# A change to a kernel

A Trainium2 kernel in raw Bass. Each change is traced through the code before it is run; then its result is given, and at the end why.

## The inputs

From the reference program:

~~~python
kernel_name = 'mk_gnn_resnorm_d1_gnn_r8_6d634c'
_drawn_inputs = setup_inputs
def setup_inputs(seed: int=0):
    np.random.seed(seed)
    _w = jnp.asarray
    def _rec_inputs():
        import jax
        import jax.numpy as jnp
        _gk = jax.random.key(seed)
        x = -0.000202 + 1 * jax.random.normal(jax.random.fold_in(_gk, 1), (12500, 64), jnp.float32)
        src = jax.random.randint(jax.random.fold_in(_gk, 2), (400000,), 0, 12500, jnp.int32)
        dst = jnp.minimum((12500 * jax.random.uniform(jax.random.fold_in(_gk, 3), (400000,)) ** 2.0).astype(jnp.int32), 99999)
        _o = jnp.argsort(dst, stable=True)
        src = src[_o]
        dst = dst[_o]
        edge_attr_64 = -8.47137e-05 + 0.99988 * jax.random.normal(jax.random.fold_in(_gk, 11), (400000, 64), jnp.float32)
        return (x, src, dst, edge_attr_64)
    x, src, dst, edge_attr_64 = _rec_inputs()
    def _L0_gnn_setup():
        import jax, jax.numpy as jnp
        import numpy as np
        D = 64
        N_ATOMS = 12500
        N_BONDS = 187500
        def _gated_mlp(x, W1, b1, W2, b2, G1, g1, G2, g2):
            h = jax.nn.silu(x @ W1 + b1)
            h = jax.nn.silu(h @ W2 + b2)
            g = jax.nn.silu(x @ G1 + g1)
            g = jax.nn.sigmoid(g @ G2 + g2)
            return h * g
        key = jax.random.key(seed)
        ks = jax.random.split(key, 8)
        s = 1.0 / np.sqrt(D)
        return {'atom_features': jax.random.normal(ks[0], (N_ATOMS, D), jnp.float32), 'bond_features': jax.random.normal(ks[1], (N_BONDS, D), jnp.float32), 'W1': jax.random.normal(ks[2], (D, D), jnp.float32) * s, 'b1': jnp.zeros((D,), jnp.float32), 'W2': jax.random.normal(ks[3], (D, D), jnp.float32) * s, 'b2': jnp.zeros((D,), jnp.float32), 'G1': jax.random.normal(ks[4], (D, D), jnp.float32) * s, 'g1': jnp.zeros((D,), jnp.float32), 'G2': jax.random.normal(ks[5], (D, D), jnp.float32) * s, 'g2': jnp.zeros((D,), jnp.float32), 'bond_atom_indices': jax.random.randint(ks[6], (N_BONDS, 2), 0, N_ATOMS, jnp.int32)}
    _L0_gnn_all = _L0_gnn_setup()
    _L0_gnn_in = {k: v for k, v in _L0_gnn_all.items() if k in ('W1', 'b1', 'W2', 'b2', 'G1', 'g1', 'G2', 'g2')}
    del _L0_gnn_all
    return {'x': x, 'src': src, 'dst': dst, 'edge_attr_64': edge_attr_64, 'L0_gnn_W1': _L0_gnn_in['W1'], 'L0_gnn_b1': _L0_gnn_in['b1'], 'L0_gnn_W2': _L0_gnn_in['W2'], 'L0_gnn_b2': _L0_gnn_in['b2'], 'L0_gnn_G1': _L0_gnn_in['G1'], 'L0_gnn_g1': _L0_gnn_in['g1'], 'L0_gnn_G2': _L0_gnn_in['G2'], 'L0_gnn_g2': _L0_gnn_in['g2']}
def setup_inputs(seed=0):
    import zlib
    import numpy as np
    out = dict(_drawn_inputs(seed))
    spreads = {'L0_gnn_b1': (0.0, 0.1),
     'L0_gnn_b2': (0.0, 0.1),
     'L0_gnn_g1': (0.0, 0.327),
     'L0_gnn_g2': (0.0, 0.1)}
    factors = {}
    for name, (base, spread) in spreads.items():
        noise = np.random.default_rng([zlib.crc32(name.encode()), seed]).standard_normal(out[name].shape)
        drawn = base * np.exp(spread * noise) if base else spread * noise
        out[name] = jnp.asarray(drawn.astype(out[name].dtype))
    for name, factor in factors.items():
        out[name] = (out[name] * factor).astype(out[name].dtype)
    return out
~~~

## The kernel

This version passes the check below.

~~~python
import numpy as np
import concourse.bass as bass
from concourse import mybir
from contextlib import ExitStack
P = 128
D = 64
NODES = 12500
EDGES = 400000
TILE = 128
TILES = 4
HALF = TILE * TILES
CHUNK = 2 * HALF
BODY = 4
CHUNKS = -(-EDGES // (CHUNK * BODY)) * BODY
HALVES = 2 * CHUNKS
WINDOW = 48
BLOCKS = -(-NODES // P)
NODES_PAD = BLOCKS * P
SUM_COLS = -(-NODES_PAD // WINDOW) * WINDOW
LEAD = 2
SLOTS = 4
ZEROS = SUM_COLS // 3, SUM_COLS * 2 // 3
WINDOWS = SUM_COLS // WINDOW
LAST_BASE = SUM_COLS - WINDOW
FINAL = 7
FINALS = BLOCKS // FINAL
DIRECT = 2
EPS = 1e-5
assert (FINAL + 1) * D <= HALF
assert FINALS * FINAL == BLOCKS and CHUNKS % BODY == 0 and CHUNKS <= HALF
assert BLOCKS == CHUNKS // BODY
def build(nc, x_nodes, x_edges, dst_firsts, dst_tiles, first_weights, second_weights, b_first, b_second, out):
    fp32, bf16, i32 = mybir.dt.float32, mybir.dt.bfloat16, mybir.dt.int32
    ALU, ACT, AX = mybir.AluOpType, mybir.ActivationFunctionType, mybir.AxisListType
    def exists(c):
        return not isinstance(c, int) or 0 <= c < CHUNKS
    def wait(eng, sem, value):
        if not isinstance(value, int) or value > 0:
            eng.wait_ge(sem, value)
    def pipeline(eng, step):
        for s in range(-LEAD, BODY):
            step(0, s)
        with eng.Fori(1, CHUNKS // BODY - 1) as j:
            for s in range(BODY):
                step(j, s)
        for s in range(BODY + LEAD):
            step(CHUNKS // BODY - 1, s)
    with ExitStack() as ctx:
        def sb(name, shape, dt=fp32):
            return ctx.enter_context(nc.sbuf_tensor(name, shape, dt))
        def ps(name, shape):
            return ctx.enter_context(nc.psum_tensor(name, shape, fp32))
        def sem(name):
            return ctx.enter_context(nc.semaphore(name))
        w1g1 = sb("w1g1", [P, P])
        w2g2 = sb("w2g2", [P, D])
        b1g1 = sb("b1g1", [P, 1])
        bias_in = sb("bias_in", [P, D])
        bias_two = sb("bias_two", [P, 2, D])
        bias_rest = sb("bias_rest", [P, 2, D])
        bias_mid = sb("bias_mid", [P, D], bf16)
        bias_rows = sb("bias_rows", [P, D], bf16)
        bias_ones = sb("bias_ones", [P, D], bf16)
        warm_rows = sb("warm_rows", [P, P], bf16)
        iota = sb("iota", [P, WINDOW])
        fold = sb("fold", [P, D])
        x_in = [sb(f"x_in{s}", [P, HALF]) for s in range(SLOTS)]
        hidden = [sb(f"hidden{s}", [P, 2, HALF]) for s in range(2)]
        silu = [sb(f"silu{s}", [P, 2 * TILES, D]) for s in range(2)]
        gate = [sb(f"gate{s}", [P, 2 * TILES, D]) for s in range(2)]
        msg = [sb(f"msg{s}", [P, 2 * TILES, D]) for s in range(2)]
        onehot = [sb(f"onehot{s}", [P, 2 * TILES, WINDOW]) for s in range(2)]
        dst_t = sb("dst_t", [P, CHUNKS, 2 * TILES], i32)
        dst_first = sb("dst_first", [P, CHUNKS], i32)
        base = sb("base", [P, CHUNKS])
        dst_starts = sb("dst_starts", [1, 2, CHUNKS], i32)
        starts = sb("starts", [1, 2, CHUNKS], i32)
        rel_ends = sb("rel_ends", [P, 2, CHUNKS])
        above = sb("above", [P, CHUNKS])
        outside = sb("outside", [P, HALF], bf16)
        chunk_outside = sb("chunk_outside", [1, CHUNKS], i32)
        most_outside = sb("most_outside", [1, 1], i32)
        rel = sb("rel", [P, CHUNKS, 2 * TILES])
        target = sb("target", [P, 1, 2 * TILES])
        staged = [sb(f"staged{s}", [P, 2, WINDOW]) for s in range(2)]
        sums = sb("sums", [P, SUM_COLS])
        x_t = sb("x_t", [D, P])
        fours = sb("fours", [D, 1])
        y = sb("y", [P, BLOCKS, D])
        sq = [sb(f"sq{s}", [P, FINAL, D]) for s in range(2)]
        stat = sb("stat", [P, 3, BLOCKS])
        eps = sb("eps", [P, 1])
        warm = sb("warm", [1, 1])
        p_first = [ps(f"p_first{s}", [P, 2, HALF]) for s in range(2)]
        p_second = [ps(f"p_second{s}", [P, 2, 2 * TILES, D]) for s in range(2)]
        w1_in, w2_in, b1_in, b2_in = sem("w1_in"), sem("w2_in"), sem("b1_in"), sem("b2_in")
        x_loaded = [sem(f"x_loaded{s}") for s in range(SLOTS)]
        dst_t_in = [sem(f"dst_t_in{k}") for k in range(2)]
        firsts_in, base_ready, starts_ready = sem("firsts_in"), sem("base_ready"), sem("starts_ready")
        fours_ready, x_t_in, x_scaled, x_added = sem("fours_ready"), sem("x_t_in"), sem("x_scaled"), sem("x_added")
        eps_ready = sem("eps_ready")
        iota_ready, consts = sem("iota_ready"), sem("consts")
        warm_rows_ready, bias_ones_ready, bias_step = sem("warm_rows_ready"), sem("bias_ones_ready"), sem("bias_step")
        first_begun, second_begun, seg_begun = sem("first_begun"), sem("second_begun"), sem("seg_begun")
        sums_zero = sem("sums_zero")
        rel_ready, rel_ended = sem("rel_ready"), sem("rel_ended")
        outside_step, outside_counted = sem("outside_step"), sem("outside_counted")
        chunk_outside_ready, most_ready = sem("chunk_outside_ready"), sem("most_ready")
        first_done, hidden_ready = sem("first_done"), sem("hidden_ready")
        second_done, silu_ready, gate_ready = sem("second_done"), sem("silu_ready"), sem("gate_ready")
        onehot_ready, msg_ready = sem("onehot_ready"), sem("msg_ready")
        biased, bias_two_in, second_warm = sem("biased"), sem("bias_two_in"), sem("second_warm")
        w_biased = sem("sweep_biased")
        seg_done, sums_staged, sums_added = sem("seg_done"), sem("sums_staged"), sem("sums_added")
        w_x, w_first = sem("sweep_x"), sem("sweep_first")
        w_hidden, w_second, w_silu, w_gate = sem("sweep_hidden"), sem("sweep_second"), sem("sweep_silu"), sem("sweep_gate")
        w_msg, w_half = sem("sweep_msg"), sem("sweep_half")
        w_target, w_onehot, w_seg, w_added = sem("sweep_target"), sem("sweep_onehot"), sem("sweep_seg"), sem("sweep_added")
        swept = sem("swept")
        fold_done, y_copied = sem("fold_done"), sem("y_copied")
        squared, summed, std_ready, rstd_ready = sem("squared"), sem("summed"), sem("std_ready"), sem("rstd_ready")
        normed, direct_normed = sem("normed"), sem("direct_normed")
        stored = sem("stored")
        def folded(f):
            banks = [p[:, o, :, :].rearrange("p t d -> p (t d)") for p in p_second for o in range(2)]
            banks += [p[:, o, :] for p in p_first for o in range(2)]
            return banks[f % 8][:, 0:FINAL * D]
        def is_direct(f):
            return f % DIRECT == 1
        def directs(f):
            return sum(is_direct(g) for g in range(f + 1))
        def copies(f):
            return f + 1 - directs(f)
        def sweep(eng, chunk_work, sems, before=None, after=None, settle=None):
            eng.wait_ge(most_ready, 1)
            most = eng.value_load(most_outside[0:1, 0:1])
            with eng.If(most > 0):
                if before:
                    before()
                eng.wait_ge(chunk_outside_ready, 1)
                with eng.Fori(0, CHUNKS) as c:
                    wide = eng.value_load(chunk_outside[0:1, bass.ds(c, 1)])
                    with eng.If(wide > 0):
                        chunk_work(c)
                    with eng.Else():
                        settle(c) if settle else eng.drain()
                        for sem, by in sems:
                            eng.sem_inc(sem, by)
                if after:
                    after()
        def norm(eng, f, source, normed):
            cols = slice(f * FINAL, (f + 1) * FINAL)
            eng.tensor_tensor(y[:, cols, :], source,
                              stat[:, 2, cols].rearrange("p (b o) -> p b o", o=1).broadcast_to([P, FINAL, D]),
                              ALU.mult).then_inc(normed, 1)
        block = ctx.enter_context(nc.Block())
        @block.sync
        def _(sp):
            def load_x(j, s):
                sp.dma_start(x_in[s][:, :], x_edges[:, bass.ds(j * SLOTS + s, 1), :].rearrange("p a n -> p (a n)"))\
                  .then_inc(x_loaded[s], 16)
            def load_dst_t(k):
                part = slice(0, BODY) if k == 0 else slice(BODY, CHUNKS)
                sp.dma_start(dst_t[:, part, :], dst_tiles[:, part, :]).then_inc(dst_t_in[k], 16)
            def load_nodes(b):
                sp.dma_start(x_t[:, :], x_nodes[:, bass.ds(b, 1), :].rearrange("d a n -> d (a n)")).then_inc(x_t_in, 16)
            load_x(0, 0)
            for h in range(2):
                sp.dma_start(dst_first[D * h:D * h + D, :], dst_firsts[h:h + 1].rearrange("o c -> (o c)")
                             .partition_broadcast(D)).then_inc(firsts_in, 16)
            sp.dma_start(dst_starts[:, :, :].rearrange("p h c -> p (h c)"), dst_firsts.rearrange("(o h) c -> o (h c)", o=1))\
              .then_inc(firsts_in, 16)
            load_x(0, 1)
            load_dst_t(0)
            load_x(0, 2)
            load_x(0, 3)
            for s in range(SLOTS):
                sp.wait_ge(first_done, s + 1)
                load_x(1, s)
                if s == 0:
                    load_dst_t(1)
            for s in range(SLOTS):
                sp.wait_ge(first_done, s + 1 + SLOTS)
                load_x(2, s)
            load_nodes(0)
            with sp.Fori(3, CHUNKS // SLOTS) as j:
                for s in range(SLOTS):
                    sp.wait_ge(first_done, j * SLOTS + (s + 1 - SLOTS))
                    load_x(j, s)
                sp.wait_ge(x_added, j - 2)
                load_nodes(j - 2)
            for b in range(BLOCKS - 2, BLOCKS):
                sp.wait_ge(x_added, b)
                load_nodes(b)
            def chunk_work(c):
                sp.wait_ge(w_added, c * WINDOWS + 1)
                sp.dma_start(x_in[0][:, :], x_edges[:, bass.ds(c, 1), :].rearrange("p a n -> p (a n)"))\
                  .then_inc(w_x, 16)
            def before():
                sp.wait_ge(sums_added, HALVES)
                sp.sem_inc(w_x, 16)
            sweep(sp, chunk_work, [(w_x, 16)], before, settle=lambda c: sp.wait_ge(w_x, c * 16 + 16))
            for f in range(FINALS):
                if is_direct(f):
                    sp.wait_ge(direct_normed, directs(f))
                else:
                    sp.wait_ge(normed, copies(f))
                sp.dma_start(out[:, f * FINAL:(f + 1) * FINAL, :], y[:, f * FINAL:(f + 1) * FINAL, :])\
                  .then_inc(stored, 16)
            sp.wait_ge(stored, 16 * FINALS)
        @block.gpsimd
        def _(pool):
            pool.memset(warm_rows[:, :], 1.0).then_inc(warm_rows_ready, 1)
            pool.memset(bias_ones[:, :], 0.0).then_inc(bias_ones_ready, 1)
            pool.wait_ge(bias_ones_ready, 1)
            for k, rows in enumerate((slice(0, 1), slice(32, 34), slice(D, D + 1), slice(D + 32, D + 34))):
                pool.memset(bias_ones[rows, :], 1.0).then_inc(bias_ones_ready, 1)
                pool.wait_ge(bias_ones_ready, k + 2)
            pool.memset(fours[:, :], 4.0).then_inc(fours_ready, 1)
            pool.memset(eps[:, :], 4 * EPS).then_inc(eps_ready, 1)
            pool.iota(iota[:, :], [[1, WINDOW]], base=0, channel_multiplier=0,
                      allow_small_or_imprecise_dtypes=True).then_inc(iota_ready, 1)
            pool.memset(sums[:, ZEROS[0]:ZEROS[1]], 0.0).then_inc(sums_zero, 1)
            pool.wait_ge(b2_in, 32)
            pool.tensor_copy(bias_rows[:, :], bias_in[:, :]).then_inc(bias_step, 1)
            pool.wait_ge(bias_step, 1)
            pool.tensor_tensor(bias_rest[:, 0, :], bias_in[:, :], bias_rows[:, :], ALU.subtract).then_inc(bias_step, 1)
            pool.wait_ge(bias_step, 2)
            pool.tensor_copy(bias_mid[:, :], bias_rest[:, 0, :]).then_inc(bias_step, 1)
            pool.wait_ge(bias_step, 3)
            pool.tensor_tensor(bias_rest[:, 1, :], bias_rest[:, 0, :], bias_mid[:, :], ALU.subtract).then_inc(bias_step, 1)
            pool.wait_ge(bias_step, 4)
            for h in range(2):
                k = D * h + 32
                pool.tensor_copy(bias_rows[k:k + 32, :], bias_rest[k:k + 32, 1, :]).then_inc(bias_step, 1)
                pool.wait_ge(bias_step, 5 + 2 * h)
                pool.tensor_copy(bias_rows[k:k + 1, :], bias_mid[k:k + 1, :]).then_inc(bias_step, 1)
                pool.wait_ge(bias_step, 6 + 2 * h)
            pool.memset(sums[:, ZEROS[1]:], 0.0).then_inc(sums_zero, 1)
            def window_starts(c):
                return nc.values_load_multi_w_load_instructions(
                    starts[0:1, :, bass.ds(c, 1)].rearrange("p h o -> p (h o)"), engines=[mybir.EngineType.Pool],
                    min_val=0, max_val=LAST_BASE,
                    skip_runtime_bounds_check_because="bases() clamps every start on the chip")[1]
            def add_nodes(b):
                pool.wait_ge(x_t_in, b * 16 + 16)
                pool.tensor_tensor(x_t[:, :], x_t[:, :], fours[:, :].broadcast_to([D, P]), ALU.mult).then_inc(x_scaled, 1)
                cols = bass.ds(b * P, P)
                pool.wait_ge(x_scaled, b + 1)
                pool.wait_ge(sums_added, b * (2 * BODY) + 4)
                pool.tensor_tensor(sums[0:D, cols], sums[0:D, cols], x_t[:, :], ALU.add).then_inc(x_added, 1)
            def add(b, s):
                c = b * BODY + s
                at = window_starts(c)
                pool.wait_ge(sums_staged, c + 1)
                for h in range(2):
                    if s == 2 and h == 0:
                        pool.wait_ge(x_added, b + 1)
                    wait(pool, sums_added, c * 2 + h)
                    pool.tensor_tensor(sums[:, bass.ds(at[h], WINDOW)], sums[:, bass.ds(at[h], WINDOW)],
                                       staged[s % 2][:, h, :], ALU.add).then_inc(sums_added, 1)
                if s == 1:
                    add_nodes(b)
            pool.wait_ge(sums_zero, 3)
            pool.wait_ge(fours_ready, 1)
            pool.wait_ge(starts_ready, 1)
            for s in range(BODY):
                add(0, s)
            with pool.Fori(1, CHUNKS // BODY) as j:
                for s in range(BODY):
                    add(j, s)
            pool.memset(fold[:, :], -1 / D).then_inc(consts, 1)
            pool.wait_ge(consts, 1)
            for h in range(2):
                pool.affine_select(out=fold[:, :], in_=fold[:, :], compare_op=ALU.not_equal, fill=1 - 1 / D,
                                   base=-D * h, pattern=[[-1, D]], channel_multiplier=1).then_inc(consts, 1)
                pool.wait_ge(consts, 2 + h)
            for f in range(FINALS):
                if not is_direct(f):
                    pool.wait_ge(rstd_ready, f + 1)
                    pool.wait_ge(y_copied, copies(f))
                    norm(pool, f, y[:, f * FINAL:(f + 1) * FINAL, :], normed)
        @block.scalar
        def _(act):
            act.dma_start(w1g1[:, :], first_weights).then_inc(w1_in, 16)
            act.dma_start(b1g1[:, :], b_first).then_inc(b1_in, 16)
            for h in range(2):
                act.dma_start(bias_in[D * h:D * h + D, :], b_second[h:h + 1].rearrange("o n -> (o n)")
                              .partition_broadcast(D)).then_inc(b2_in, 16)
            act.dma_start(bias_two[:, :, :].rearrange("p k d -> p (k d)"), b_second.rearrange("k d -> (k d)")
                          .partition_broadcast(P)).then_inc(bias_two_in, 16)
            act.wait_ge(warm_rows_ready, 1)
            act.activation(warm[:, :], warm_rows[0:1, 0:1], ACT.Silu)
            act.dma_start(w2g2[:, :], second_weights).then_inc(w2_in, 16)
            def first(s, hidden_ready):
                act.activation(hidden[s % 2][:, :, :], p_first[s % 2][:, :, :], ACT.Silu, bias=b1g1[:, 0:1])\
                   .then_inc(hidden_ready, 1)
            def second(s, silu_ready, gate_ready):
                act.activation(silu[s % 2][:, :, :], p_second[s % 2][:, 0, :, :], ACT.Silu).then_inc(silu_ready, 1)
                act.activation(gate[s % 2][:, :, :], p_second[s % 2][:, 1, :, :], ACT.Tanh, scale=0.5).then_inc(gate_ready, 1)
            def step(j, s):
                c = j * BODY + s
                if exists(c):
                    act.wait_ge(second_done, c + 1)
                    wait(act, msg_ready, c - 1)
                    second(s, silu_ready, gate_ready)
                if exists(c + 2):
                    if isinstance(j, int) and c == -2:
                        act.wait_ge(b1_in, 16)
                    act.wait_ge(first_done, c + 3)
                    first(s + 2, hidden_ready)
            pipeline(act, step)
            def chunk_work(c):
                act.wait_ge(w_first, c + 1)
                first(0, w_hidden)
                act.wait_ge(w_second, c + 1)
                second(0, w_silu, w_gate)
            sweep(act, chunk_work, [(w_hidden, 1), (w_silu, 1), (w_gate, 1)])
            act.activation(warm[:, :], warm_rows[0:1, 0:1], ACT.Sqrt)
            act.wait_ge(eps_ready, 1)
            for f in range(FINALS + 1):
                if f < FINALS:
                    act.wait_ge(fold_done, f + 1)
                    if f >= 2:
                        act.wait_ge(summed, f - 1)
                    act.activation(sq[f % 2][:, :, :].rearrange("p b d -> p (b d)"), folded(f), ACT.Square, scale=0.125)\
                       .then_inc(squared, 1)
                    if not is_direct(f):
                        act.activation(y[:, f * FINAL:(f + 1) * FINAL, :].rearrange("p b d -> p (b d)"), folded(f), ACT.Copy)\
                           .then_inc(y_copied, 1)
                if f:
                    cols = slice((f - 1) * FINAL, f * FINAL)
                    act.wait_ge(summed, f)
                    act.activation(stat[:, 1, cols], stat[:, 0, cols], ACT.Sqrt, bias=eps[:, 0:1]).then_inc(std_ready, 1)
        @block.vector
        def _(dve):
            def hot(s, relative, onehot_ready):
                dve.tensor_tensor(onehot[s % 2][:, :, :],
                                  iota[:, :].rearrange("p (o w) -> p o w", o=1).broadcast_to([P, 2 * TILES, WINDOW]),
                                  relative.rearrange("p h (i o) -> p (h i) o", o=1)
                                  .broadcast_to([P, 2 * TILES, WINDOW]),
                                  ALU.is_equal).then_inc(onehot_ready, 1)
            def message(s, msg_ready):
                dve.scalar_tensor_tensor(msg[s % 2][:, :, :], gate[s % 2][:, :, :], 1.0, silu[s % 2][:, :, :],
                                         ALU.add, ALU.mult).then_inc(msg_ready, 1)
            def preset(biased):
                dve.tensor_copy(p_second[0][:, :, :, :], bias_two[:, :, :].rearrange("p k (o d) -> p k o d", o=1)
                                .broadcast_to([P, 2, 2 * TILES, D])).then_inc(biased, 1)
            def gated(c, s):
                dve.wait_ge(silu_ready, c + 1)
                dve.wait_ge(gate_ready, c + 1)
                message(s, msg_ready)
            def step(j, s):
                c = j * BODY + s
                if isinstance(j, int) and c == -2:
                    dve.memset(sums[:, 0:ZEROS[0]], 0.0).then_inc(sums_zero, 1)
                    dve.wait_ge(bias_two_in, 16)
                    dve.wait_ge(second_warm, 1)
                    preset(biased)
                    bases()
                    dve.wait_ge(dst_t_in[0], 16)
                    dve.wait_ge(base_ready, 1)
                    relative(0)
                    dve.wait_ge(iota_ready, 1)
                if exists(c) and s % 2 == 0:
                    gated(c, s)
                if exists(c - 1):
                    dve.wait_ge(seg_done, c)
                    wait(dve, sums_added, c * 2 - 4)
                    dve.tensor_copy(staged[(s - 1) % 2][:, :, :], p_first[(s - 1) % 2][:, :, 0:WINDOW])\
                       .then_inc(sums_staged, 1)
                if exists(c) and s % 2 == 1:
                    gated(c, s)
                if s % 2 == 0 and exists(c) and exists(c + 2):
                    preset(biased)
                if s == 3 and exists(c + 1):
                    if isinstance(j, int) and j == 0:
                        dve.wait_ge(dst_t_in[1], 16)
                    relative(j + 1)
                if exists(c + 1):
                    if s == 3 or isinstance(j, int) and c == -1:
                        dve.wait_ge(rel_ready, j + 1 + (s + 1) // BODY)
                    hot(s + 1, rel[:, bass.ds(c + 1, 1), :], onehot_ready)
                if exists(c) and s == 0:
                    rel_extremes(j)
                if isinstance(j, int) and c == CHUNKS - 3:
                    flag_outside()
                if isinstance(j, int) and c == CHUNKS - 1:
                    most()
            def relative(j):
                chunks = bass.ds(j * BODY, BODY)
                dve.tensor_tensor(rel[:, chunks, :], dst_t[:, chunks, :],
                                  base[:, chunks].rearrange("p (c o) -> p c o", o=1).broadcast_to([P, BODY, 2 * TILES]),
                                  ALU.subtract).then_inc(rel_ready, 1)
            def bases():
                dve.wait_ge(firsts_in, 48)
                dve.tensor_scalar(base[:, :], dst_first[:, :], 0.0, float(LAST_BASE), ALU.max, ALU.min)\
                   .then_inc(base_ready, 1)
                dve.tensor_scalar(starts[:, :, :], dst_starts[:, :, :], 0.0, float(LAST_BASE), ALU.max, ALU.min)\
                   .then_inc(starts_ready, 1)
            def rel_extremes(j):
                chunks = bass.ds(j * BODY, BODY)
                dve.tensor_reduce(rel_ends[:, 0, chunks], rel[:, chunks, :], AX.X, ALU.max).then_inc(rel_ended, 1)
                dve.tensor_reduce(rel_ends[:, 1, chunks], rel[:, chunks, :], AX.X, ALU.min).then_inc(rel_ended, 1)
            def flag_outside():
                dve.wait_ge(rel_ended, 2 * (CHUNKS // BODY))
                dve.tensor_scalar(above[:, :], rel_ends[:, 0, :], float(WINDOW - 1), None, ALU.is_gt)\
                   .then_inc(outside_step, 1)
                dve.wait_ge(outside_step, 1)
                dve.memset(outside[:, CHUNKS:], 0.0).then_inc(outside_step, 1)
                dve.scalar_tensor_tensor(outside[:, 0:CHUNKS], rel_ends[:, 1, :], 0.0, above[:, :], ALU.is_lt, ALU.add)\
                   .then_inc(outside_step, 1)
            def most():
                dve.wait_ge(outside_counted, 1)
                dve.tensor_copy(chunk_outside[:, :], p_second[0][0:1, 0, :, :].rearrange("p t d -> p (t d)")[:, 0:CHUNKS]).then_inc(chunk_outside_ready, 1)
                dve.tensor_reduce(most_outside[:, :], p_second[0][0:1, 0, :, :].rearrange("p t d -> p (t d)")[:, 0:CHUNKS], AX.X, ALU.max).then_inc(most_ready, 1)
            pipeline(dve, step)
            def chunk_work(c):
                chunk = bass.ds(c, 1)
                dve.wait_ge(w_target, c * (3 + WINDOWS) + 1)
                dve.tensor_scalar(target[:, :, :], rel[:, chunk, :], float(WINDOW), float(1 << 20),
                                  ALU.is_lt, ALU.mult).then_inc(w_target, 1)
                dve.wait_ge(w_target, c * (3 + WINDOWS) + 2)
                dve.scalar_tensor_tensor(target[:, :, :], rel[:, chunk, :], 0.0, target[:, :, :],
                                         ALU.is_ge, ALU.mult).then_inc(w_target, 1)
                dve.wait_ge(w_target, c * (3 + WINDOWS) + 3)
                dve.tensor_tensor(target[:, :, :], target[:, :, :], dst_t[:, chunk, :], ALU.add).then_inc(w_target, 1)
                dve.wait_ge(w_silu, c + 1)
                dve.wait_ge(w_gate, c + 1)
                preset(w_biased)
                message(0, w_msg)
                with dve.Fori(0, WINDOWS) as w:
                    n = c * WINDOWS + w
                    dve.wait_ge(w_target, c * (3 + WINDOWS) + w + 4)
                    hot(0, target[:, :, :], w_onehot)
                    dve.wait_ge(w_onehot, n + 1)
                    dve.tensor_scalar(target[:, :, :], target[:, :, :], float(WINDOW), None, ALU.subtract)\
                       .then_inc(w_target, 1)
                    dve.wait_ge(w_seg, n + 1)
                    window = bass.ds(w * WINDOW, WINDOW)
                    dve.tensor_tensor(sums[:, window], sums[:, window], p_first[1][:, 0, 0:WINDOW], ALU.add)\
                       .then_inc(w_half, 1)
                    dve.wait_ge(w_half, n + 1)
                    dve.tensor_tensor(sums[:, window], sums[:, window], p_first[1][:, 1, 0:WINDOW], ALU.add)\
                       .then_inc(w_added, 1)
            def before():
                dve.wait_ge(sums_added, HALVES)
                preset(w_biased)
                dve.sem_inc(w_added, 1)
                dve.sem_inc(w_target, 1)
            sweep(dve, chunk_work, [(w_target, 3 + WINDOWS), (w_biased, 1), (w_msg, 1), (w_onehot, WINDOWS),
                                    (w_half, WINDOWS), (w_added, WINDOWS)], before,
                  after=lambda: dve.drain().then_inc(swept, 1))
            def variance(f):
                cols = slice(f * FINAL, (f + 1) * FINAL)
                dve.wait_ge(squared, f + 1)
                dve.tensor_reduce(stat[:, 0, cols], sq[f % 2][:, :, :], AX.X, ALU.add).then_inc(summed, 1)
            def inverse(f):
                cols = slice(f * FINAL, (f + 1) * FINAL)
                dve.wait_ge(std_ready, f + 1)
                dve.reciprocal(stat[:, 2, cols], stat[:, 1, cols]).then_inc(rstd_ready, 1)
                if is_direct(f):
                    dve.wait_ge(rstd_ready, f + 1)
                    norm(dve, f, folded(f).rearrange("p (b d) -> p b d", d=D), direct_normed)
            for f in range(FINALS + 1):
                if f < FINALS:
                    variance(f)
                if f:
                    inverse(f - 1)
        @block.tensor
        def _(pe):
            def keep_warm(n):
                for _ in range(n):
                    pe.matmul(p_first[0][:, 0, :], warm_rows[:, :],
                              warm_rows[:, :].rearrange("p (o n) -> p o n", o=1).broadcast_to([P, TILES, P]),
                              start=True, stop=True, skip_group_check=True)
            pe.wait_ge(warm_rows_ready, 1)
            for o in range(2):
                warm = pe.matmul(p_second[0][:, o, :, :].rearrange("p t d -> p (t d)"), warm_rows[:, :],
                                 warm_rows[:, :].rearrange("p (o n) -> p o n", o=1).broadcast_to([P, TILES, P]),
                                 start=True, stop=True, skip_group_check=True)
            warm.then_inc(second_warm, 1)
            keep_warm(9)
            pe.wait_ge(w1_in, 16)
            def first(s, first_done):
                pe.sem_inc(first_begun, 1)
                for h in range(2):
                    rows = slice(D * h, D * h + D)
                    for o in range(2):
                        to = slice(D * o, D * o + D)
                        last = pe.matmul(p_first[s % 2][to, h, :], w1g1[rows, to], x_in[s % SLOTS][rows, :],
                                         start=True, stop=True)
                last.then_inc(first_done, 1)
            def second(s, second_done):
                pe.sem_inc(second_begun, 1)
                for o in range(2 if s % 2 else 0):
                    rows = slice(D * o, D * o + D)
                    for m in range(2):
                        pe.matmul(p_second[s % 2][D * m:D * m + D, o, :, :], bias_ones[rows, :],
                                  bias_rows[rows, :].rearrange("p (o n) -> p o n", o=1).broadcast_to([D, 2 * TILES, D]),
                                  start=True, stop=False, skip_group_check=True)
                for t in range(2 * TILES):
                    edges = slice(t * D, t * D + D)
                    for o in range(2):
                        rows = slice(D * o, D * o + D)
                        for h in range(2):
                            last = pe.matmul(p_second[s % 2][D * h:D * h + D, o, t, :], hidden[s % 2][rows, h, edges],
                                             w2g2[rows, :], start=False, stop=True, skip_group_check=True)
                last.then_inc(second_done, 1)
            def segment(s, p_seg, seg_done):
                pe.sem_inc(seg_begun, 1)
                for t in range(2 * TILES):
                    to = slice(D * (t % 2), D * (t % 2) + D)
                    for h in range(2):
                        edges = slice(D * h, D * h + D)
                        last = pe.matmul(p_seg[to, h, 0:WINDOW], msg[s % 2][edges, t, :], onehot[s % 2][edges, t, :],
                                         start=(t < 2), stop=(t >= 2 * TILES - 2), skip_group_check=True)
                last.then_inc(seg_done, 1)
            def begin():
                for c in range(4):
                    if c > 1:
                        if c == 2:
                            pe.wait_ge(bias_ones_ready, 5)
                            pe.wait_ge(bias_step, 8)
                            pe.wait_ge(w2_in, 16)
                            pe.wait_ge(biased, 1)
                        pe.wait_ge(hidden_ready, c - 1)
                        second(c - 2, second_done)
                    pe.wait_ge(x_loaded[c], 16)
                    first(c, first_done)
            def sums_of(c, s):
                pe.wait_ge(onehot_ready, c + 1)
                pe.wait_ge(msg_ready, c + 1)
                if not isinstance(c, int) or c + 2 < CHUNKS:
                    pe.wait_ge(hidden_ready, c + 3)
                if isinstance(c, int) and c >= CHUNKS - 2:
                    pe.wait_ge(sums_staged, c - 1)
                segment(s, p_first[s % 2], seg_done)
            begin()
            with pe.Fori(0, CHUNKS // BODY - 1) as j:
                for s in range(BODY):
                    c = j * BODY + s
                    sums_of(c, s)
                    if s % 2 == 0:
                        pe.wait_ge(biased, j * (BODY // 2) + (s // 2 + 2))
                    pe.wait_ge(gate_ready, c + 1)
                    second(s + 2, second_done)
                    pe.wait_ge(sums_staged, c + 1)
                    pe.wait_ge(x_loaded[s], j * 16 + 32)
                    first(s + 4, first_done)
            for s in range(BODY):
                c = CHUNKS - BODY + s
                if s == 3:
                    pe.wait_ge(gate_ready, CHUNKS - 1)
                    pe.wait_ge(outside_step, 3)
                    pe.matmul(p_second[0][:, 0, :, :].rearrange("p t d -> p (t d)"), warm_rows[:, :],
                              outside[:, :], start=True, stop=True, skip_group_check=True).then_inc(outside_counted, 1)
                sums_of(c, s)
                if s < 2:
                    if s == 0:
                        pe.wait_ge(biased, CHUNKS // 2)
                    pe.wait_ge(gate_ready, c + 1)
                    second(s + 2, second_done)
            def chunk_work(c):
                pe.wait_ge(w_x, c * 16 + 32)
                first(0, w_first)
                pe.wait_ge(w_hidden, c + 1)
                pe.wait_ge(w_biased, c + 1)
                second(0, w_second)
                with pe.Fori(0, WINDOWS) as w:
                    n = c * WINDOWS + w
                    pe.wait_ge(w_msg, c + 1)
                    pe.wait_ge(w_onehot, n + 1)
                    pe.wait_ge(w_added, n + 1)
                    segment(0, p_first[1], w_seg)
            sweep(pe, chunk_work, [(w_first, 1), (w_second, 1), (w_seg, WINDOWS)],
                  before=lambda: pe.wait_ge(sums_added, HALVES),
                  after=lambda: pe.wait_ge(swept, 1))
            pe.wait_ge(chunk_outside_ready, 1)
            keep_warm(4)
            pe.wait_ge(consts, 3)
            pe.wait_ge(sums_added, HALVES)
            pe.wait_ge(x_added, BLOCKS)
            for f in range(FINALS):
                if f >= 8:
                    pe.wait_ge(squared, f - 7)
                    if is_direct(f - 8):
                        pe.wait_ge(direct_normed, directs(f - 8))
                    else:
                        pe.wait_ge(y_copied, copies(f - 8))
                for b in range(FINAL):
                    n = f * FINAL + b
                    for o in range(2):
                        nodes = slice(n * P + o * D, n * P + (o + 1) * D)
                        last = pe.matmul(folded(f)[o * D:(o + 1) * D, b * D:(b + 1) * D], sums[:, nodes], fold[:, :],
                                         start=True, stop=True, skip_group_check=True)
                last.then_inc(fold_done, 1)
def kernel(x, src, dst, edge_attr_64, L0_gnn_W1, L0_gnn_b1, L0_gnn_W2, L0_gnn_b2,
           L0_gnn_G1, L0_gnn_g1, L0_gnn_G2, L0_gnn_g2):
    import concourse.bacc as bacc
    from concourse.bass_utils import run_bass_kernel_spmd
    f32 = np.float32
    e = np.zeros((CHUNKS * CHUNK, D), f32)
    e[:EDGES] = np.asarray(edge_attr_64)
    d = np.full((CHUNKS * CHUNK,), NODES, np.int32)
    d[:EDGES] = np.asarray(dst)
    n = np.zeros((NODES_PAD, D), f32)
    n[:NODES] = np.asarray(x)
    w1g1 = np.concatenate([np.asarray(L0_gnn_W1), np.asarray(L0_gnn_G1)], 1)
    w2g2 = np.concatenate([np.asarray(L0_gnn_W2), np.asarray(L0_gnn_G2)], 0)
    arrays = {
        "x_nodes": n.T.reshape(D, BLOCKS, P),
        "x_edges": e.reshape(CHUNKS, 2, HALF, D).transpose(1, 3, 0, 2).reshape(P, CHUNKS, HALF),
        "dst_firsts": d.reshape(CHUNKS, 2, HALF)[:, :, 0].T,
        "dst_tiles": d.reshape(CHUNKS, 2, 2 * TILES, D).transpose(1, 3, 0, 2).reshape(P, CHUNKS, 2 * TILES),
        "w_first": np.concatenate([w1g1, w1g1], 0),
        "w_second": w2g2,
        "b_first": np.concatenate([np.asarray(L0_gnn_b1), np.asarray(L0_gnn_g1)]).reshape(P, 1),
        "b_second": np.stack([np.asarray(L0_gnn_b2), np.asarray(L0_gnn_g2)], 0),
    }
    arrays = {k: np.ascontiguousarray(v) for k, v in arrays.items()}
    nc = bacc.Bacc("TRN2", target_bir_lowering=False, num_devices=1)
    args = [nc.dram_tensor(k, v.shape, mybir.dt.from_np(v.dtype), kind="ExternalInput").ap()
            for k, v in arrays.items()]
    out = nc.dram_tensor("out", (P, BLOCKS, D), mybir.dt.float32, kind="ExternalOutput").ap()
    build(nc, *args, out)
    r = run_bass_kernel_spmd(nc, [arrays], core_ids=[0])
    return np.ascontiguousarray(r.results[0]["out"].transpose(1, 0, 2).reshape(NODES_PAD, D)[:NODES])
~~~

## The check

Each version is built for the chip and then run in the instruction-level simulator with its race detector on. The run must end, and the outputs must be finite and agree with the reference within bounds. A version can fail by a data race, a semaphore race, a deadlock, NaN or inf, wrong values, a read of memory that it has not written, or a refusal by the build. The simulator fills memory that was never written with NaN and refuses most reads of bytes that still belong to an earlier tile. The race detector takes semaphore waits and drains, with what follows from them, as order. Queue order serves between TensorE's matmuls and transposes, except in the row-tile case below; on another engine it does not order a compute instruction's write after an earlier compute instruction's read, whatever the distance. It also counts as data races, when nothing orders them, two engines on one PSUM bank and 32-partition quadrant, reads included; two matmuls from different row tiles of one tiling mode into one bank and quadrant; and two Pool instructions in which different Q7 cores both read or both write the same 16 partitions, the cores being counted from each operand's start partition. A wait on an engine's compute instruction covers its earlier compute instructions. Most reads of SBUF or PSUM bytes last written under another tensor's name are refused, padding included.

## Change 1, to the kernel above

~~~diff
--- before.py
+++ after.py
@@ -93,23 +93,24 @@
         warm = sb("warm", [1, 1])
         p_first = [ps(f"p_first{s}", [P, 2, HALF]) for s in range(2)]
         p_second = [ps(f"p_second{s}", [P, 2, 2 * TILES, D]) for s in range(2)]
-        w1_in, w2_in, b1_in, b2_in = sem("w1_in"), sem("w2_in"), sem("b1_in"), sem("b2_in")
+        w1_in, w2_in, b1_in = sem("w1_in"), sem("w2_in"), sem("b1_in")
         x_loaded = [sem(f"x_loaded{s}") for s in range(SLOTS)]
-        dst_t_in = [sem(f"dst_t_in{k}") for k in range(2)]
-        firsts_in, base_ready, starts_ready = sem("firsts_in"), sem("base_ready"), sem("starts_ready")
+        dst_t_in = sem("dst_t_in")
+        firsts_in, starts_in, base_ready, starts_ready = sem("firsts_in"), sem("starts_in"), sem("base_ready"), sem("starts_ready")
         fours_ready, x_t_in, x_scaled, x_added = sem("fours_ready"), sem("x_t_in"), sem("x_scaled"), sem("x_added")
         eps_ready = sem("eps_ready")
         iota_ready, consts = sem("iota_ready"), sem("consts")
         warm_rows_ready, bias_ones_ready, bias_step = sem("warm_rows_ready"), sem("bias_ones_ready"), sem("bias_step")
         first_begun, second_begun, seg_begun = sem("first_begun"), sem("second_begun"), sem("seg_begun")
-        sums_zero = sem("sums_zero")
+        sums_zero, sums_third_zero = sem("sums_zero"), sem("sums_third_zero")
         rel_ready, rel_ended = sem("rel_ready"), sem("rel_ended")
         outside_step, outside_counted = sem("outside_step"), sem("outside_counted")
         chunk_outside_ready, most_ready = sem("chunk_outside_ready"), sem("most_ready")
         first_done, hidden_ready = sem("first_done"), sem("hidden_ready")
         second_done, silu_ready, gate_ready = sem("second_done"), sem("silu_ready"), sem("gate_ready")
         onehot_ready, msg_ready = sem("onehot_ready"), sem("msg_ready")
-        biased, bias_two_in, second_warm = sem("biased"), sem("bias_two_in"), sem("second_warm")
+        biased, bias_two_in, bias_in_ready, second_warm = (sem("biased"), sem("bias_two_in"), sem("bias_in_ready"),
+                                                           sem("second_warm"))
         w_biased = sem("sweep_biased")
         seg_done, sums_staged, sums_added = sem("seg_done"), sem("sums_staged"), sem("sums_added")
         w_x, w_first = sem("sweep_x"), sem("sweep_first")
@@ -131,10 +132,10 @@
             return sum(is_direct(g) for g in range(f + 1))
         def copies(f):
             return f + 1 - directs(f)
-        def sweep(eng, chunk_work, sems, before=None, after=None, settle=None):
+        def sweep(eng, chunk_work, sems, before=None, after=None, settle=None, finish=None):
             eng.wait_ge(most_ready, 1)
             most = eng.value_load(most_outside[0:1, 0:1])
-            with eng.If(most > 0):
+            def work():
                 if before:
                     before()
                 eng.wait_ge(chunk_outside_ready, 1)
@@ -148,6 +149,15 @@
                             eng.sem_inc(sem, by)
                 if after:
                     after()
+            if finish:
+                with eng.If(most < 1):
+                    finish()
+                with eng.Else():
+                    work()
+                    finish()
+            else:
+                with eng.If(most > 0):
+                    work()
         def norm(eng, f, source, normed):
             cols = slice(f * FINAL, (f + 1) * FINAL)
             eng.tensor_tensor(y[:, cols, :], source,
@@ -159,36 +169,39 @@
             def load_x(j, s):
                 sp.dma_start(x_in[s][:, :], x_edges[:, bass.ds(j * SLOTS + s, 1), :].rearrange("p a n -> p (a n)"))\
                   .then_inc(x_loaded[s], 16)
-            def load_dst_t(k):
-                part = slice(0, BODY) if k == 0 else slice(BODY, CHUNKS)
-                sp.dma_start(dst_t[:, part, :], dst_tiles[:, part, :]).then_inc(dst_t_in[k], 16)
+            def load_dst_t(j):
+                part = bass.ds(j * BODY, BODY)
+                sp.dma_start(dst_t[:, part, :], dst_tiles[:, part, :]).then_inc(dst_t_in, 16)
             def load_nodes(b):
                 sp.dma_start(x_t[:, :], x_nodes[:, bass.ds(b, 1), :].rearrange("d a n -> d (a n)")).then_inc(x_t_in, 16)
             load_x(0, 0)
+            load_x(0, 1)
+            load_dst_t(0)
             for h in range(2):
                 sp.dma_start(dst_first[D * h:D * h + D, :], dst_firsts[h:h + 1].rearrange("o c -> (o c)")
                              .partition_broadcast(D)).then_inc(firsts_in, 16)
             sp.dma_start(dst_starts[:, :, :].rearrange("p h c -> p (h c)"), dst_firsts.rearrange("(o h) c -> o (h c)", o=1))\
-              .then_inc(firsts_in, 16)
-            load_x(0, 1)
-            load_dst_t(0)
+              .then_inc(starts_in, 16)
             load_x(0, 2)
             load_x(0, 3)
-            for s in range(SLOTS):
-                sp.wait_ge(first_done, s + 1)
-                load_x(1, s)
-                if s == 0:
-                    load_dst_t(1)
-            for s in range(SLOTS):
-                sp.wait_ge(first_done, s + 1 + SLOTS)
-                load_x(2, s)
-            load_nodes(0)
-            with sp.Fori(3, CHUNKS // SLOTS) as j:
+            load_dst_t(1)
+            for j in range(1, 3):
+                for s in range(SLOTS):
+                    sp.wait_ge(first_done, (j - 1) * SLOTS + s + 1)
+                    load_x(j, s)
+                wait(sp, x_added, j - 1)
+                load_nodes(j - 1)
+                load_dst_t(j + 1)
+            with sp.Fori(3, CHUNKS // SLOTS - 1) as j:
                 for s in range(SLOTS):
                     sp.wait_ge(first_done, j * SLOTS + (s + 1 - SLOTS))
                     load_x(j, s)
-                sp.wait_ge(x_added, j - 2)
-                load_nodes(j - 2)
+                sp.wait_ge(x_added, j - 1)
+                load_nodes(j - 1)
+                load_dst_t(j + 1)
+            for s in range(SLOTS):
+                sp.wait_ge(first_done, CHUNKS - 2 * SLOTS + s + 1)
+                load_x(CHUNKS // SLOTS - 1, s)
             for b in range(BLOCKS - 2, BLOCKS):
                 sp.wait_ge(x_added, b)
                 load_nodes(b)
@@ -221,7 +234,12 @@
             pool.iota(iota[:, :], [[1, WINDOW]], base=0, channel_multiplier=0,
                       allow_small_or_imprecise_dtypes=True).then_inc(iota_ready, 1)
             pool.memset(sums[:, ZEROS[0]:ZEROS[1]], 0.0).then_inc(sums_zero, 1)
-            pool.wait_ge(b2_in, 32)
+            pool.wait_ge(bias_two_in, 16)
+            pool.wait_ge(sums_zero, 1)
+            for h in range(2):
+                rows = slice(D * h, D * h + D)
+                pool.tensor_copy(bias_in[rows, :], bias_two[rows, h, :]).then_inc(bias_in_ready, 1)
+            pool.wait_ge(bias_in_ready, 2)
             pool.tensor_copy(bias_rows[:, :], bias_in[:, :]).then_inc(bias_step, 1)
             pool.wait_ge(bias_step, 1)
             pool.tensor_tensor(bias_rest[:, 0, :], bias_in[:, :], bias_rows[:, :], ALU.subtract).then_inc(bias_step, 1)
@@ -236,6 +254,9 @@
                 pool.wait_ge(bias_step, 5 + 2 * h)
                 pool.tensor_copy(bias_rows[k:k + 1, :], bias_mid[k:k + 1, :]).then_inc(bias_step, 1)
                 pool.wait_ge(bias_step, 6 + 2 * h)
+            pool.wait_ge(starts_in, 16)
+            pool.tensor_scalar(starts[:, :, :], dst_starts[:, :, :], 0.0, float(LAST_BASE), ALU.max, ALU.min)\
+                .then_inc(starts_ready, 1)
             pool.memset(sums[:, ZEROS[1]:], 0.0).then_inc(sums_zero, 1)
             def window_starts(c):
                 return nc.values_load_multi_w_load_instructions(
@@ -261,7 +282,8 @@
                                        staged[s % 2][:, h, :], ALU.add).then_inc(sums_added, 1)
                 if s == 1:
                     add_nodes(b)
-            pool.wait_ge(sums_zero, 3)
+            pool.wait_ge(sums_zero, 2)
+            pool.wait_ge(sums_third_zero, 1)
             pool.wait_ge(fours_ready, 1)
             pool.wait_ge(starts_ready, 1)
             for s in range(BODY):
@@ -284,9 +306,6 @@
         def _(act):
             act.dma_start(w1g1[:, :], first_weights).then_inc(w1_in, 16)
             act.dma_start(b1g1[:, :], b_first).then_inc(b1_in, 16)
-            for h in range(2):
-                act.dma_start(bias_in[D * h:D * h + D, :], b_second[h:h + 1].rearrange("o n -> (o n)")
-                              .partition_broadcast(D)).then_inc(b2_in, 16)
             act.dma_start(bias_two[:, :, :].rearrange("p k d -> p (k d)"), b_second.rearrange("k d -> (k d)")
                           .partition_broadcast(P)).then_inc(bias_two_in, 16)
             act.wait_ge(warm_rows_ready, 1)
@@ -353,12 +372,13 @@
             def step(j, s):
                 c = j * BODY + s
                 if isinstance(j, int) and c == -2:
-                    dve.memset(sums[:, 0:ZEROS[0]], 0.0).then_inc(sums_zero, 1)
+                    dve.memset(sums[:, 0:ZEROS[0]], 0.0).then_inc(sums_third_zero, 1)
+                    dve.wait_ge(firsts_in, 32)
+                    bases(slice(0, BODY))
                     dve.wait_ge(bias_two_in, 16)
                     dve.wait_ge(second_warm, 1)
                     preset(biased)
-                    bases()
-                    dve.wait_ge(dst_t_in[0], 16)
+                    dve.wait_ge(dst_t_in, 16)
                     dve.wait_ge(base_ready, 1)
                     relative(0)
                     dve.wait_ge(iota_ready, 1)
@@ -374,8 +394,9 @@
                 if s % 2 == 0 and exists(c) and exists(c + 2):
                     preset(biased)
                 if s == 3 and exists(c + 1):
+                    dve.wait_ge(dst_t_in, j * 16 + 32)
                     if isinstance(j, int) and j == 0:
-                        dve.wait_ge(dst_t_in[1], 16)
+                        dve.wait_ge(base_ready, 2)
                     relative(j + 1)
                 if exists(c + 1):
                     if s == 3 or isinstance(j, int) and c == -1:
@@ -383,6 +404,8 @@
                     hot(s + 1, rel[:, bass.ds(c + 1, 1), :], onehot_ready)
                 if exists(c) and s == 0:
                     rel_extremes(j)
+                if isinstance(j, int) and c == 1:
+                    bases(slice(BODY, CHUNKS))
                 if isinstance(j, int) and c == CHUNKS - 3:
                     flag_outside()
                 if isinstance(j, int) and c == CHUNKS - 1:
@@ -392,12 +415,9 @@
                 dve.tensor_tensor(rel[:, chunks, :], dst_t[:, chunks, :],
                                   base[:, chunks].rearrange("p (c o) -> p c o", o=1).broadcast_to([P, BODY, 2 * TILES]),
                                   ALU.subtract).then_inc(rel_ready, 1)
-            def bases():
-                dve.wait_ge(firsts_in, 48)
-                dve.tensor_scalar(base[:, :], dst_first[:, :], 0.0, float(LAST_BASE), ALU.max, ALU.min)\
+            def bases(part):
+                dve.tensor_scalar(base[:, part], dst_first[:, part], 0.0, float(LAST_BASE), ALU.max, ALU.min)\
                    .then_inc(base_ready, 1)
-                dve.tensor_scalar(starts[:, :, :], dst_starts[:, :, :], 0.0, float(LAST_BASE), ALU.max, ALU.min)\
-                   .then_inc(starts_ready, 1)
             def rel_extremes(j):
                 chunks = bass.ds(j * BODY, BODY)
                 dve.tensor_reduce(rel_ends[:, 0, chunks], rel[:, chunks, :], AX.X, ALU.max).then_inc(rel_ended, 1)
@@ -480,7 +500,7 @@
                                  warm_rows[:, :].rearrange("p (o n) -> p o n", o=1).broadcast_to([P, TILES, P]),
                                  start=True, stop=True, skip_group_check=True)
             warm.then_inc(second_warm, 1)
-            keep_warm(9)
+            keep_warm(6)
             pe.wait_ge(w1_in, 16)
             def first(s, first_done):
                 pe.sem_inc(first_begun, 1)
@@ -573,28 +593,29 @@
                     pe.wait_ge(w_onehot, n + 1)
                     pe.wait_ge(w_added, n + 1)
                     segment(0, p_first[1], w_seg)
+            def finish():
+                pe.wait_ge(chunk_outside_ready, 1)
+                keep_warm(4)
+                pe.wait_ge(consts, 3)
+                pe.wait_ge(sums_added, HALVES)
+                pe.wait_ge(x_added, BLOCKS)
+                for f in range(FINALS):
+                    if f >= 8:
+                        pe.wait_ge(squared, f - 7)
+                        if is_direct(f - 8):
+                            pe.wait_ge(direct_normed, directs(f - 8))
+                        else:
+                            pe.wait_ge(y_copied, copies(f - 8))
+                    for b in range(FINAL):
+                        n = f * FINAL + b
+                        for o in range(2):
+                            nodes = slice(n * P + o * D, n * P + (o + 1) * D)
+                            last = pe.matmul(folded(f)[o * D:(o + 1) * D, b * D:(b + 1) * D], sums[:, nodes], fold[:, :],
+                                             start=True, stop=True, skip_group_check=True)
+                    last.then_inc(fold_done, 1)
             sweep(pe, chunk_work, [(w_first, 1), (w_second, 1), (w_seg, WINDOWS)],
                   before=lambda: pe.wait_ge(sums_added, HALVES),
-                  after=lambda: pe.wait_ge(swept, 1))
-            pe.wait_ge(chunk_outside_ready, 1)
-            keep_warm(4)
-            pe.wait_ge(consts, 3)
-            pe.wait_ge(sums_added, HALVES)
-            pe.wait_ge(x_added, BLOCKS)
-            for f in range(FINALS):
-                if f >= 8:
-                    pe.wait_ge(squared, f - 7)
-                    if is_direct(f - 8):
-                        pe.wait_ge(direct_normed, directs(f - 8))
-                    else:
-                        pe.wait_ge(y_copied, copies(f - 8))
-                for b in range(FINAL):
-                    n = f * FINAL + b
-                    for o in range(2):
-                        nodes = slice(n * P + o * D, n * P + (o + 1) * D)
-                        last = pe.matmul(folded(f)[o * D:(o + 1) * D, b * D:(b + 1) * D], sums[:, nodes], fold[:, :],
-                                         start=True, stop=True, skip_group_check=True)
-                last.then_inc(fold_done, 1)
+                  after=lambda: pe.wait_ge(swept, 1), finish=finish)
 def kernel(x, src, dst, edge_attr_64, L0_gnn_W1, L0_gnn_b1, L0_gnn_W2, L0_gnn_b2,
            L0_gnn_G1, L0_gnn_g1, L0_gnn_G2, L0_gnn_g2):
     import concourse.bacc as bacc
~~~

### Trace

1. The hunks, in order.
 - Semaphores: `b2_in` goes and `bias_in_ready`, `starts_in` and `sums_third_zero` arrive. The pair `dst_t_in[0..1]` becomes one semaphore, `dst_t_in`.
 - `sweep` gains `finish`, with an If/Else that holds it in both arms.
 - SP: `dst_t` is loaded in 98 pieces of `BODY` = 4 chunks. Node loads move one trip, and the last `x` row leaves the loop.
 - Pool: `bias_in` is copied from `bias_two`. `starts` is computed on Pool. The zero waits are split.
 - ACT: two bias DMAs are removed.
 - DVE: `bases(part)` runs in two parts, with new waits on `dst_t_in` and `base_ready`.
 - PE: `keep_warm(6)`, and the tail moves into `finish`.

2. Constants. 400000 / 4096 rounds up to 98, so CHUNKS = 392, HALVES = 784 and BLOCKS = 98. SUM_COLS = 262 × 48 = 12576, and ZEROS = 4192 and 8384. No tile grows, so no space sum is needed.

3. Pool bias copies. Each copies `bias_two[rows, h, :]` to `bias_in[rows, :]`, for rows 0–63 and 64–127. All 128 rows of `bias_in` are written before `pool.tensor_copy(bias_rows...)`, behind `bias_in_ready` 2. `bias_two` is filled by a DMA over 128 partitions, and `pool.wait_ge(bias_two_in, 16)` covers it; that semaphore has one DMA. Could the copy that starts at partition 64 use other Q7 cores than the memset of `sums` just before it? Counted from the operand start, cores 0–3 would write rows 64–127, where the memset used cores 4–7. `pool.wait_ge(sums_zero, 1)` stands between and covers earlier Pool work as well. That wait is unambiguous, since DVE's increment has moved to `sums_third_zero` and Pool's second one comes later. The wait on `bias_in_ready` 2 separates the copies from the full-width ones that follow.

4. `starts` on Pool. `tensor_scalar` reads `dst_starts`, int32 in SBUF on partition 0, behind `starts_in` 16, a semaphore with one DMA. It writes `starts`, and `window_starts` reads it after `pool.wait_ge(starts_ready, 1)`. Both operands are in SBUF, so the rule that GpSimd has no PSUM does not arise. The preceding 32-row copies are closed by `bias_step` 8. Before the adds, `sums_zero` 2 and `sums_third_zero` 1 cover all three thirds of `sums`.

5. DVE bases. `firsts_in` now has two DMAs, and the wait is for their full total, 32. `bases(slice(0, 4))` feeds `relative(0)` behind `base_ready` 1. `bases(slice(4, 392))` runs at c = 1, and `base_ready` 2 is waited for at j = 0, s = 3, before `relative(1)`. Later trips follow that same wait. The column ranges are disjoint.

6. SP counts. `dst_t` pieces 0 and 1 are loaded first, 2 and 3 at j = 1 and 2, and 4 to 97 in the loop j = 3..96: 98 pieces, 1568 increments. DVE's largest wait is at j = 96, 96 × 16 + 32 = 1568, so the totals agree. At j = 97, s = 3, `exists(392)` is false and there is no wait. `x` row 97 waits for `first_done` at 392 − 8 + s + 1 = 385 + s, so chunk 384 + s, the slot's last user, is done.

7. Node loads. j = 1 loads node block 0 and j = 2 waits for `x_added` 1 and loads block 1. The loop waits for j − 1 and loads up to block 95; blocks 96 and 97 follow. One is in flight at a time, so `x_t_in` stays unambiguous. Could `x_added` j − 1 deadlock SP? It needs block j − 2 through chunk 4(j − 2) + 1, whose `x` rows and `dst_t` piece j − 2 were issued earlier. No cycle appears.

8. `dst_t_in`, first trip. SP issues `load_dst_t(0)`, then the three index DMAs, `load_x(0, 2)`, `load_x(0, 3)` and `load_dst_t(1)`, with no SP wait anywhere between. Both pieces increment `dst_t_in` by 16. DVE does `dve.wait_ge(dst_t_in, 16)` and then `relative(0)`, which reads `dst_t[:, 0:4, :]`. Can piece 1 help to meet the 16? The Trainium skill's DMA page says completion is not FIFO per issuing engine, and that two DMAs in flight on one semaphore can fill each other's count, since up to 16 SDMA engines post separately. Issue order on SP therefore does not close it. No other wait by DVE before `relative(0)` is on `dst_t_in`; whether one of them also covers piece 0 is not traced here. The removed pair of semaphores had kept these two counts apart.

9. `dst_t_in`, middle trip. Before SP issues piece j + 1 it waits for `first_done` 4j and `x_added` j − 1. PE's `first` for chunk 4j − 1 waits for `sums_staged` 4j − 4, that is, chunk 4j − 5 staged. DVE does that at step 4j − 4, after step 4j − 5 (body j − 2, s = 3) waited for 16j. So piece j need not have landed by then. Piece j + 1 may be in flight when DVE waits for 16(j + 1) before `relative(j)`. The partial total is thus present on the steady trips as well as the first, and for piece 96: piece 97 is issued behind piece 96 in the same way.

10. The consequence has two faces. If the counted piece and the next are both in flight at the wait, it can be met by different increments, and if it is met early, `relative` reads a piece that has not fully landed. The first would be a property of the semaphore use, present unless something else shows the counted piece landed; the second needs unlucky timing. What a detector that keeps each queue's completions in order would report is not shown by these lines.

11. `finish`. Both arms issue the same waits and `fold_done` increments, 14 each. In the work arm `after` waits for `swept` before the folds. In the other arm DVE and Pool write nothing further into `sums`, and `sums_added` 784 and `x_added` 98 order the reads. `chunk_outside_ready` still precedes `keep_warm(4)`. Six warm matmuls instead of nine change timing only; `second_warm` still stands on the earlier pair.

12. Weighing. The Pool moves, the node loads, the tail and all counts close on named lines. The shared `dst_t_in` is not closed on the lines named here: from the start, two DMAs can be in flight on it, and DVE waits for a partial total. A semaphore race is expected, ahead of any data race on `dst_t` that would follow from it. The remaining doubt is whether two DMAs on one SP queue are taken as ordered.

Verdict before the run: it fails with a semaphore race (chance of passing: 23 in 100).

### Result

The version passed the check.

## Why change 1 passed

A near version failed with a data race:

~~~text
RaceCondition: Serialization hazard (Pool instruction with Q7 core 4 writing SBUF partitions 64-79 then Pool instruction with Q7 core 0 writing SBUF partitions 64-79): the earlier instruction is Pool instruction #15 and engine Pool is only synchronized with Pool instructions through #10 when the current instruction issues; two Q7 cores both reading, or both writing, the same 16 SBUF partitions at the same time can corrupt data and hang the Pool engine (seen on trn2 hardware). Make the Pool engine wait for the earlier instruction's completion before it issues the current one.
Earlier instruction:
[cut]
~~~

From that version to this one:

~~~diff
--- before.py
+++ after.py
@@ -103,5 +103,5 @@
         warm_rows_ready, bias_ones_ready, bias_step = sem("warm_rows_ready"), sem("bias_ones_ready"), sem("bias_step")
         first_begun, second_begun, seg_begun = sem("first_begun"), sem("second_begun"), sem("seg_begun")
-        sums_zero = sem("sums_zero")
+        sums_zero, sums_third_zero = sem("sums_zero"), sem("sums_third_zero")
         rel_ready, rel_ended = sem("rel_ready"), sem("rel_ended")
         outside_step, outside_counted = sem("outside_step"), sem("outside_counted")
@@ -236,4 +236,5 @@
             pool.memset(sums[:, ZEROS[0]:ZEROS[1]], 0.0).then_inc(sums_zero, 1)
             pool.wait_ge(bias_two_in, 16)
+            pool.wait_ge(sums_zero, 1)
             for h in range(2):
                 rows = slice(D * h, D * h + D)
@@ -282,5 +283,6 @@
                 if s == 1:
                     add_nodes(b)
-            pool.wait_ge(sums_zero, 3)
+            pool.wait_ge(sums_zero, 2)
+            pool.wait_ge(sums_third_zero, 1)
             pool.wait_ge(fours_ready, 1)
             pool.wait_ge(starts_ready, 1)
@@ -371,5 +373,5 @@
                 c = j * BODY + s
                 if isinstance(j, int) and c == -2:
-                    dve.memset(sums[:, 0:ZEROS[0]], 0.0).then_inc(sums_zero, 1)
+                    dve.memset(sums[:, 0:ZEROS[0]], 0.0).then_inc(sums_third_zero, 1)
                     dve.wait_ge(firsts_in, 32)
                     bases(slice(0, BODY))
~~~

The place the near version broke is the new pair `pool.tensor_copy(bias_in[rows, :], bias_two[rows, h, :])`. For `h` = 1 the operands start at partition 64, so core 0 writes partitions 64–79. Earlier Pool instructions over 128 partitions write those partitions with core 4: `eps`, `iota` and the `sums` memset. The message shows exactly this, core 4 then core 0 on 64–79, with Pool synchronized only through #10. Instruction #15 is cut; it is likely one of those three.

`pool.wait_ge(sums_zero, 1)` keeps it right, since the memset it names is the last of them and a wait covers the engine's earlier work. It works because the DVE memset now increments `sums_third_zero`; on a shared `sums_zero` DVE's increment could have met the wait. The later waits were split to 2 and 1 accordingly. The rule is in the message and in the check's own text. The passing kernel filled `bias_in` by DMA and had no such pair without a wait between.

The shared `dst_t_in` also passed the check. The pass does not settle the chip; not run there.

The trace in hindsight. The forecast was wrong. Step 3 closed the Pool hazard correctly. Step 8 took it that pieces 0 and 1 can both be in flight at `dve.wait_ge(dst_t_in, 16)`, and steps 10 and 12 took it that the check would report it. Step 10 itself noted that the detector's treatment was not shown, and step 12 still ranked it as expected. The printed rules do not settle this; they should have lowered the confidence.

Piece 97 may be in flight at the wait for 1552, at DVE's j = 95. The wait after it, 96 × 16 + 32 = 1568, equals all 98 pieces' increments, so it is unambiguous. The separate pair `dst_t_in[0]`, `dst_t_in[1]` protected the original.

To carry over. When a Pool instruction is added on a partition slice that does not start at 0, check for a Pool wait covering the earlier full-width instructions, on a semaphore whose other increments are each ordered after that wait or after the increments it counts. A partial-total wait over two in-flight DMAs is a chip hazard by the DMA page.
